# Residual MLP plus routed experts, twice, with attention between, over 4096 tokens

A Trainium2 kernel in raw Bass, and a series of changes to it. Each change is traced through the code, then its result is given.

The 4096 tokens are handled as eight chunks of 512 rows (`NC` 8, four tiles of 128 each), and every engine runs its own program, ordered against the others by counted semaphores. For each chunk Vector's `stats_of` makes mean and variance. Pool's `norm` then makes the reciprocal deviation, writes the normalised rows to `y_all` and rewrites `x_all` through `lin`. Tensor's `turn` transposes the rows into `m.side`, Scalar's `aT_of` moves them to `aT_all`, and `route`, `logits_of`, `th_of` and `mix_of` make the routing values. Apart from Pool's and the first calls for chunk 0, these calls sit in numbered slots, `norms(c)`, beside the eight steps of MLP turn `c`; turn `c`, from 0 to 2, prepares chunks `c * 3 + 1` to `c * 3 + 3`, as far as chunk 7, and Tensor runs `up` two steps ahead of `down`, with slot `EARLY` just before `up` step 2. In the second layer `NORMED` is 1, because chunk 0 arrives already normalised in `y`.

## The inputs

The reference program's inputs, by name, type and shape:

~~~text
L0_attn_x: float32 [2, 2048, 256]
L0_attn_Wp: float32 [256, 40]
L0_attn_bp: float32 [40]
L0_attn_Wv: float32 [256, 256]
L0_attn_Wo: float32 [256, 256]
L0_ffn_attn_nw: float32 [256]
L0_ffn_attn_nb: float32 [256]
L0_ffn_wg: float32 [256, 8]
L0_ffn_inter_w: float32 [8, 256, 1024]
L0_ffn_inter_b: float32 [8, 1024]
L0_ffn_output_w: float32 [8, 1024, 256]
L0_ffn_output_b: float32 [8, 256]
L0_ffn_res_inter_w: float32 [256, 1024]
L0_ffn_res_inter_b: float32 [1024]
L0_ffn_res_output_w: float32 [1024, 256]
L0_ffn_res_output_b: float32 [256]
L0_ffn_res_coef: float32 [256, 2]
~~~

## The kernel

This version passes the check below. Parts that the changes do not touch are left out, as marked.

~~~python
from contextlib import ExitStack
from collections import namedtuple
from math import sqrt
import concourse.bass as bass
from concourse import mybir
F32, F32R, F16, I32, U32 = (mybir.dt.float32, mybir.dt.float32r, mybir.dt.float16, mybir.dt.int32,
                            mybir.dt.uint32)
ALU = mybir.AluOpType
ACT = mybir.ActivationFunctionType
AX = mybir.AxisListType.X
P = 128
D = 256
KD = D // P
BATCH, SEQ = 2, 2048
TOKENS = BATCH * SEQ
NT = TOKENS // P
TT = 4
CH = TT * P
NC = TOKENS // CH
INTER = 1024
NK = INTER // P
NE = 8
CAP = TOKENS // NE
assert CAP == CH
NG = NE + 2
LN_EPS, FFN_EPS = 1e-5, 1e-12
H, DEPTH, DH = 8, 5, 32
NF = 2 ** DEPTH
ROW = D + 2
HG = 4
QC = SEQ // CH
MASKED = -30000.0
UP_BANKS = 2
H_RING, HS_RING = 2, 4
AHEAD = 2
EARLY = -1
LATE = (2, 1)
LAST = NC + NE - 1
Programs = namedtuple("Programs", "sync gpsimd vector scalar tensor sems mlp")
def subset_coefficient(m):
    return sum(0.5 ** d for d in range(max(m, 1), DEPTH + 1)) / DEPTH
def whole(ap, n):
    return ap.rearrange("(a n) -> a n", a=1).to_broadcast([n, ap.shape[0]])
def macaron(nc, x, Wp, bp, Wv, Wo, nw, nb, wg, inter_w, inter_b, output_w, output_b,
            res_inter_w, res_inter_b, res_output_w, res_output_b, res_coef, out):
    x_tiles = x.rearrange("b (t p) d -> p (b t) d", p=P)
    slots_in = nc.dram_tensor("slots_in", [2 * TOKENS, ROW], F32).ap()
    moe_rows = nc.dram_tensor("moe_rows", [TOKENS + CAP, D], F32).ap()
    with ExitStack() as top:
        def sb(name, shape, dt=F32):
            return top.enter_context(nc.sbuf_tensor(name, shape, dt))
# ... lines 52 to 67 left out
        x_in = [top.enter_context(nc.semaphore(f"x_in{i}")) for i in range(3)]
        w1_in = top.enter_context(nc.semaphore("w1_in"))
# ... lines 70 to 89 left out
            def _(sp):
                ffn.sync(sp)
                attention.sync(sp)
            @block.gpsimd
            def _(pool):
                ffn.gpsimd(pool)
                attention.gpsimd(pool)
            @block.vector
            def _(dve):
                beside, rest = attention.vector(dve)
                ffn.vector(dve, beside)
                rest()
            @block.scalar
            def _(act):
                beside, rest = attention.scalar(act)
                ffn.scalar(act, beside)
                rest()
            @block.tensor
            def _(pe):
                beside, rest = attention.tensor(pe)
                ffn.tensor(pe, beside)
                rest()
def load_x(nc, mem, sp, x_tiles, x_in, c):
    rows = slice(c * TT, (c + 1) * TT)
    sp.dma_start(mem["x_all"][:, rows, :], x_tiles[:, rows, :]).then_inc(x_in[min(c, 2)], 16)
def constants(nc, mem, wg, res_coef, nw, nb, inter_b, res_inter_b, res_inter_w, x_tiles, x_in, w1_in):
    id32, id16, mask16, before16 = mem["id32"], mem["id16"], mem["mask16"], mem["before16"]
    NV = NE * NK + NK + 2 * KD
    with ExitStack() as ctx:
        rows = ctx.enter_context(nc.sbuf_tensor("vec_rows", [NV, P], F32))
        ids = ctx.enter_context(nc.sbuf_tensor("token_ids", [P, NT], I32))
        ranks = ctx.enter_context(nc.sbuf_tensor("rank_ids", [P, NE], I32))
        vec_ps = ctx.enter_context(nc.psum_tensor("vec_ps", [P, NV], F32))
        loaded = ctx.enter_context(nc.semaphore("c_loaded"))
        filled = ctx.enter_context(nc.semaphore("c_filled"))
        made = ctx.enter_context(nc.semaphore("c_made"))
        turned = ctx.enter_context(nc.semaphore("c_turned"))
        block = ctx.enter_context(nc.Block())
        @block.sync
        def _(sp):
            n0 = NE * NK
            load_x(nc, mem, sp, x_tiles, x_in, 0)
            sp.dma_start(rows[0:n0, :], inter_b.rearrange("e (k p) -> (e k) p", p=P)).then_inc(loaded, 16)
            sp.dma_start(rows[n0:n0 + NK, :], res_inter_b.rearrange("(k p) -> k p", p=P)).then_inc(loaded, 16)
            sp.dma_start(rows[n0 + NK:n0 + NK + KD, :], nw.rearrange("(k p) -> k p", p=P)).then_inc(loaded, 16)
            sp.dma_start(rows[n0 + NK + KD:NV, :], nb.rearrange("(k p) -> k p", p=P)).then_inc(loaded, 16)
            with nc.allow_non_contiguous_dma("router weights, once"):
                sp.dma_start(mem["wgc"][:, :, 0:NE], wg.rearrange("(k p) e -> p k e", p=P)).then_inc(loaded, 16)
# ... lines 138 to 166 left out
        def _(pe):
            pe.wait_ge(filled, 6)
            pe.wait_ge(loaded, 96)
            nc.tensor.transpose(vec_ps[:], rows[:], id32[0:NV, 0:NV]).then_inc(turned, 1)
        @block.vector
        def _(dve):
            dve.wait_ge(turned, 1)
            nc.vector.tensor_copy(mem["vecT"][:], vec_ps[:]).then_inc(made, 1)
class Mlp:
    def __init__(self, nc, ctx, sems, tag):
        def sb(name, shape, dt=F32):
            return ctx.enter_context(nc.sbuf_tensor(f"{tag}_{name}", shape, dt))
        def sem(name):
            return sems.enter_context(nc.semaphore(f"{tag}_{name}"))
# ... lines 181 to 184 left out
        self.up_ps = [ctx.enter_context(nc.psum_tensor(f"{tag}_up{i}", [P, CH], F32)) for i in range(UP_BANKS)]
        self.down_ps = [ctx.enter_context(nc.psum_tensor(f"{tag}_down{i}", [P, CH], F32)) for i in range(TT)]
        self.side = [ctx.enter_context(nc.psum_tensor(f"{tag}_side{i}", [P, CH], F32)) for i in range(2)]
# ... lines 188 to 194 left out
    def split_x_hi(self, dve, c, source):
        if not (isinstance(c, int) and c == 0):
            dve.wait_ge(self.up_done, c * NK)
        self.nc.vector.tensor_copy(self.x_hi[:], source).then_inc(self.x_hid, 1)
    def split_x_lo(self, dve, c, source):
        dve.wait_ge(self.x_hid, c + 1)
        self.nc.vector.tensor_tensor(self.x_lo[:], source, self.x_hi[:], ALU.subtract).then_inc(self.x_split, 1)
    def up(self, pe, c, k, w1_hi, w1_lo, first):
        nc = self.nc
# ... lines 204 to 223 left out
    def split_h(self, dve, c, k, first):
# ... lines 225 to 228 left out
        h, hi, lo = self.h[:, k % H_RING, :], self.h_hi[:, k % HS_RING, :], self.h_lo[:, k % HS_RING, :]
        nc.vector.tensor_tensor(lo, h, hi, ALU.subtract).then_inc(self.h_split, 1)
    def down(self, pe, c, k, w2_hi, w2_lo, first):
        nc = self.nc
# ... lines 233 to 243 left out
    def tensor_chunk(self, pe, c, weights, first=False, beside=None):
        for s in range(NK + AHEAD):
            if beside and s == UP_BANKS and EARLY in beside:
                beside[EARLY]()
            if s < NK:
                w1_hi, w1_lo, _, _ = weights(pe, s, True)
                self.up(pe, c, s, w1_hi, w1_lo, first)
            if s >= AHEAD:
                k = s - AHEAD
                _, _, w2_hi, w2_lo = weights(pe, k, False)
                self.down(pe, c, k, w2_hi, w2_lo, first)
                if beside and k in beside:
                    beside[k]()
def split_sems(ctx, nc, tag, names):
    return {n: ctx.enter_context(nc.semaphore(f"{tag}_{n}")) for n in names.split()}
def wait_carried(nc, dve, scratch, sem, value):
    dve.wait_ge(sem, value)
    nc.vector.memset(scratch, 0.0)
W_RING, W_AHEAD = 8, 4
class ExpertFeed:
    WEIGHT_CHUNKS = NC // 2
    ROW_CHUNKS = NC // 2 + -(-TT * ROW // (KD * CH))
# ... lines 266 to 277 left out
    def load_half(self, sp, e, half, sem, value):
        HALF = NK // 2
        sp.wait_ge(sem, value)
        sp.dma_start(self.raw1[:, half], self.w1_rows[e, :, :, half * HALF * P:(half + 1) * HALF * P]).then_inc(self.w_in[half], 16)
        sp.dma_start(self.raw2[:, half], self.w2_rows[e, :, half * HALF:(half + 1) * HALF, :]).then_inc(self.w_in[half], 16)
    def load_rows(self, sp, e, waits):
        for sem, value in waits:
            sp.wait_ge(sem, value)
        sp.dma_start(self.rows, self.in_rows[e]).then_inc(self.rows_in, 16)
def ffn_programs(nc, ctx, sems, mem, layer, x_tiles, x_in, res_w1, res_w2, res_b2, inter_w, output_w, output_b, slots_in,
                 moe_rows, out, w1_in):
    last_layer = layer == 1
    NORMED = layer
# ... lines 291 to 294 left out
    def sb(name, shape, dt=F32):
        return ctx.enter_context(nc.sbuf_tensor(f"{tag}_{name}", shape, dt))
# ... lines 297 to 307 left out
    with nc.sbuf_tensor(f"{tag}_y_all", [P, NT, ROW], F32) as y_all:
# ... lines 309 to 336 left out
    eb2_in = [sems.enter_context(nc.semaphore(f"{tag}_eb2_in{i}")) for i in range(2)]
    e_in = [sems.enter_context(nc.semaphore(f"{tag}_e_in{i}")) for i in range(2)]
# ... lines 339 to 342 left out
    w_in = [w1_in] + [sems.enter_context(nc.semaphore(f"{tag}_w_in{i}")) for i in range(1, 3)]
    NB = NE * NK + NK
# ... lines 345 to 347 left out
    def sync(sp):
# ... lines 349 to 356 left out
        for rows, width, done in ((slots_in, ROW, "zeroed"),) + (((moe_rows, D, "moe_zeroed"),) if layer == 0 else ()):
            for i in range(TOKENS // CH):
                sp.dma_start(rows[i * CH:(i + 1) * CH, :].rearrange("(p a) d -> p a d", a=TT),
                             zeros[:, 0:width].unsqueeze(1).to_broadcast([P, TT, width])).then_inc(s[done], 16)
        def store_x(c, at, after=None):
            if last_layer:
                sp.wait_ge(s["updated"], c + 1 if after is None else after)
                sp.dma_start(out[at:at + CH, :].rearrange("(t p) d -> p t d", p=P),
                             x_all[:, c * TT:(c + 1) * TT, :]).then_inc(s["x_out"], 16)
        def load_eb2(e, half):
            sp.dma_start(eb2[:, half, :], output_b[e].rearrange("(a n) -> a n", a=1).to_broadcast([P, D])).then_inc(eb2_in[half], 16)
        HALF = NK // 2
# ... lines 369 to 371 left out
        if last_layer:
            sp.wait_ge(s["x_made"], NC)
        store_x(NC - 1, (NC - 1) * CH, 4)
        for half in range(2):
# ... lines 376 to 389 left out
                sp.wait_ge(m.evacuated, first_late + (e - 1))
                load_eb2(e, half)
                feed.load_half(sp, e, 1, s["e_split"], (e - 1) * NK + 2 * HALF)
        if last_layer:
            rows = out[(NC - 1) * CH:NC * CH, :].rearrange("(t p) d -> p t d", p=P)
            sp.wait_ge(s["stored"], 16 * TT * NE)
            sp.dma_start(y[:], rows).then_inc(s["last_in"], 16)
            for half in range(2):
                at = slice(half * TT // 2, (half + 1) * TT // 2)
                sp.wait_ge(s["updated"], NC - 1 + half + 1)
                sp.dma_start(rows[:, at, :], y[:, at, :]).then_inc(s["last_out"], 16)
            sp.wait_ge(s["last_out"], 32)
    def gpsimd(pool):
        nc.gpsimd.memset(zeros[:], 0.0).then_inc(s["zeros_ready"], 1)
        nc.gpsimd.tensor_scalar(y_all[:, :, D], mem["spare"][:], 1.0 - TOKENS, None, ALU.add)
        def norm(a):
            mean, r = mv[:, a % 2, :, 0], rstd[:, a % 2]
            rows = slice(a * TT, (a + 1) * TT)
            if a < NORMED:
                nc.gpsimd.tensor_copy(y_all[:, rows, 0:D], y[:])
            else:
                pool.wait_ge(s["var_ready"], a + 1 - NORMED)
                nc.gpsimd.tensor_tensor(r.rearrange("p a t -> p (a t)"), var[:, a % 2].rearrange("p a t -> p (a t)"),
                                        mem["minus_half"][:], ALU.pow).then_inc(s["rstd_ready"], 1)
                pool.wait_ge(s["rstd_ready"], a + 1 - NORMED)
                for t in range(TT):
                    i = nc.gpsimd.tensor_scalar(y_all[:, a * TT + t, 0:D], x_all[:, a * TT + t, :], mean[:, t:t + 1],
                                                r[:, 1, t:t + 1], ALU.subtract, ALU.mult)
                i.then_inc(s["y_ready"], 1)
            nc.gpsimd.tensor_scalar(lin[:, 0, :], r[:, 0, :], 0.5, 1.0, ALU.mult, ALU.add)
            nc.gpsimd.tensor_tensor(lin[:, 1, :], mean, r[:, 0, :], ALU.mult).then_inc(s["lin_ready"], 1)
            pool.wait_ge(s["lin_ready"], a * 2 + 1)
            nc.gpsimd.tensor_scalar(lin[:, 1, :], lin[:, 1, :], -0.5, None, ALU.mult).then_inc(s["lin_ready"], 1)
            pool.wait_ge(s["lin_ready"], a * 2 + 2)
            for t in range(TT):
                i = nc.gpsimd.tensor_scalar(x_all[:, a * TT + t, :], x_all[:, a * TT + t, :], lin[:, 0, t:t + 1],
                                            lin[:, 1, t:t + 1], ALU.mult, ALU.add)
            i.then_inc(s["x_made"], 1)
        for a in range(NC):
            norm(a)
        pool.wait_ge(s["x_made"], NC)
        pool.wait_ge(s["scatter_ready"], 1)
        pool.wait_ge(s["zeroed"], 16 * (TOKENS // CH))
        for t in range(NT):
            nc.gpsimd.indirect_dma_start(
                out=slots_in, out_offset=bass.IndirectOffsetOnAxis(ap=scatter_at[:, t:t + 1], axis=0),
                in_=y_all[:, t, :], in_offset=None).then_inc(s["scattered"], 16)
        pool.wait_ge(s["scattered"], 16 * NT)
        def give_back(e, first=False):
            if not first:
                pool.wait_ge(s["idled"], e)
            pool.wait_ge(s["to_ready"], e + 1)
            pool.wait_ge(s["done_ready"], e + 1)
            nc.gpsimd.tensor_tensor(pool_idle[:], mem["minus_half"][:, 0:1], mem["minus_half"][:, 0:1],
                                    ALU.mult).then_inc(s["idled"], 1)
            for t in range(TT):
                nc.gpsimd.indirect_dma_start(
                    out=to_rows, out_offset=bass.IndirectOffsetOnAxis(ap=to[:, t:t + 1], axis=0),
                    in_=part[:, t, :], in_offset=None, **how).then_inc(s["stored"], 16)
        how = dict(compute_op=ALU.add) if last_layer else {}
        if last_layer:
            pool.wait_ge(s["x_out"], 16 * (NC + 1))
        else:
            pool.wait_ge(s["moe_zeroed"], 16 * (TOKENS // CH))
        give_back(0, first=True)
        with pool.Fori(1, NE) as e:
            give_back(e)
        pool.wait_ge(s["stored"], 16 * TT * NE)
    def vector(dve, beside=None):
        v = nc.vector
        def stats_of(a):
            if not NORMED and a in (1, 2):
                dve.wait_ge(x_in[a], 16 if a == 1 else 16 * (NC - 2))
            if a >= 2:
                dve.wait_ge(s["x_made"], a - 1)
            n = (a - NORMED) * 2
            for t in range(TT):
                i = v.bn_stats(stats[:, t, :], x_all[:, a * TT + t, :])
            i.then_inc(s["stat_chain"], 1)
            wait_carried(nc, dve, idle[:], s["stat_chain"], n + 1)
            for t in range(TT):
                i = v.bn_aggr(mv[:, a % 2, t, :], stats[:, t, :])
            i.then_inc(s["stat_chain"], 1)
            dve.wait_ge(s["stat_chain"], n + 2)
            v.tensor_scalar(var[:, a % 2, 0, :], mv[:, a % 2, :, 1], LN_EPS, None, ALU.add)
            v.tensor_scalar(var[:, a % 2, 1, :], mv[:, a % 2, :, 1], 1.0 + FFN_EPS, FFN_EPS * LN_EPS, ALU.mult,
                            ALU.add).then_inc(s["var_ready"], 1)
        def logits_of(a):
            dve.wait_ge(s["logits_done"], a + 1)
            v.tensor_copy(logits[:, bass.ds(a * TT, TT), :],
                          m.side[0][:, 0:TT * NG].rearrange("p (t g) -> p t g", g=NG)).then_inc(s["logits_read"], 1)
            dve.wait_ge(s["logits_read"], a + 1)
            v.tensor_tensor(dif[:], logits[:, bass.ds(a * TT, TT), NE], logits[:, bass.ds(a * TT, TT), NE + 1],
                            ALU.subtract).then_inc(s["dif_ready"], 1)
        def mix_of(a):
            dve.wait_ge(s["th_ready"], a + 1)
            v.tensor_scalar(c0[:, bass.ds(a * TT, TT)], th[:], 0.25, 0.25, ALU.mult, ALU.add)
            v.tensor_scalar(c1[:, bass.ds(a * TT, TT)], th[:], -0.25, 0.25, ALU.mult, ALU.add)
        def empty(c, turn):
            if turn > c:
                dve.wait_ge(s["stored"], 16 * TT * NE)
            if turn == 0:
                dve.wait_ge(s["b2_in"], 16)
            dve.wait_ge(m.down_done, turn * NK + NK)
            for t in range(TT):
                i = v.tensor_tensor(part[:, t, :], m.down_ps[t][:, 0:D], b2[:], ALU.add)
            i.then_inc(m.evacuated, 1)
            dve.wait_ge(m.evacuated, turn + 1)
            dve.wait_ge(s["x_made"], c + 1)
            for t in range(TT):
                i = v.scalar_tensor_tensor(x_all[:, c * TT + t, :], part[:, t, :], c0[:, c * TT + t:c * TT + t + 1],
                                           x_all[:, c * TT + t, :], ALU.mult, ALU.add)
            i.then_inc(s["updated"], 1)
        def empty_last():
            c, half = NC - 1, TT // 2
            dve.wait_ge(s["stored"], 16 * TT * NE)
            if last_layer:
                dve.wait_ge(s["last_in"], 16)
            dve.wait_ge(m.down_done, LAST * NK + NK)
            for n in range(2):
                for t in range(n * half, (n + 1) * half):
                    i = v.tensor_tensor(part[:, t, :], m.down_ps[t][:, 0:D], b2[:], ALU.add)
                i.then_inc(m.evacuated, 1)
                dve.wait_ge(m.evacuated, LAST + n + 1)
                for t in range(n * half, (n + 1) * half):
                    x = y[:, t, :] if last_layer else x_all[:, c * TT + t, :]
                    i = v.scalar_tensor_tensor(x, part[:, t, :], c0[:, c * TT + t:c * TT + t + 1], x, ALU.mult, ALU.add)
                i.then_inc(s["updated"], 1)
        def rows_T(c):
            return aT_all[:, NC - 1 - c]
        def mlp(c, beside=None, turn=None):
            turn = c if turn is None else turn
            for k in range(NK):
                if k == NK - 1:
                    dve.wait_ge(s["aT_all_ready"], c + 2)
                    m.split_x_hi(dve, turn + 1, rows_T(c + 1))
                m.split_h(dve, turn, k, turn == 0)
                if k == NK - 1:
                    m.split_x_lo(dve, turn + 1, rows_T(c + 1))
                for f in (beside or {}).get(k, ()):
                    f()
            empty(c, turn)
        def mlp_before_experts(c, beside, after):
            for k in range(NK):
                m.split_h(dve, c, k, False)
                for f in beside.get(k, ()):
                    f()
            dve.wait_ge(s["e_aT_ready"], 1)
            m.split_x_hi(dve, c + 1, aT[:])
            m.split_x_lo(dve, c + 1, aT[:])
            for f in after:
                f()
            empty(c, c)
        def mlp_last(beside):
            for k in range(NK):
                m.split_h(dve, LAST, k, False)
                for f in beside.get(k, ()):
                    f()
            empty_last()
        def norms(c):
            a, b, d = c * 3 + 1, c * 3 + 2, c * 3 + 3
            at = {0: [lambda: logits_of(d - 3), lambda: stats_of(a)], 2: [lambda: mix_of(d - 3)],
                  5: [lambda: logits_of(a)], 6: [lambda: mix_of(a)]}
            if c:
                at[0].insert(0, lambda: mix_of(b - 3))
            if b < NC:
                at[3] = [lambda: stats_of(b)]
                at[7] = [lambda: logits_of(b)]
                at[5].append(lambda: stats_of(d))
            return at
        if not NORMED:
            dve.wait_ge(x_in[0], 16)
            stats_of(0)
        for i, (parts, raw) in enumerate(pieces):
            dve.wait_ge(s["w_hid"], i + 1)
            v.tensor_tensor(parts[1], raw, parts[0], ALU.subtract).then_inc(s["w_split"], 1)
            if i == 0:
                dve.wait_ge(s["aT_all_ready"], 1)
                m.split_x_hi(dve, 0, rows_T(0))
                m.split_x_lo(dve, 0, rows_T(0))
        mlp(0, norms(0))
        chain = [0]
        def link(i):
            chain[0] += 1
            i.then_inc(s["gate"], 1)
            dve.wait_ge(s["gate"], chain[0])
        rank = mem["rank"][:].unsqueeze(1).to_broadcast([P, NT, NE])
        gates = logits[:, :, 0:NE]
        def bc_e(ap):
            return ap.unsqueeze(2).to_broadcast([P, ap.shape[1], NE])
        def choose():
            link(v.tensor_reduce(top[:], gates, AX, ALU.max))
            v.tensor_tensor(lm[:], gates, bc_e(top[:]), ALU.subtract).then_inc(s["lm_ready"], 1)
            link(v.tensor_tensor(eq[:], gates, bc_e(top[:]), ALU.is_equal))
            link(v.tensor_tensor(eq[:], eq[:], rank, ALU.mult))
            link(v.tensor_reduce(best[:], eq[:], AX, ALU.max))
            link(v.tensor_tensor(hot[:], rank, bc_e(best[:]), ALU.is_equal))
            v.tensor_copy(hot16[:], hot[:]).then_inc(s["hot_ready"], 1)
            link(v.tensor_scalar(base[:], best[:], float(-CAP), float(NE * CAP), ALU.mult, ALU.add))
        def place():
            dve.wait_ge(s["counted"], 1)
# ... lines 591 to 609 left out
        def weigh():
            dve.wait_ge(s["ex_ready"], 1)
            link(v.tensor_reduce(t0[:], ex[:], AX, ALU.add))
            link(v.reciprocal(rec[:], t0[:]))
            v.tensor_tensor(y_all[:, :, D + 1], rec[:], c1[:], ALU.mult).then_inc(s["scatter_ready"], 1)
        def also(at, more):
            return {k: at.get(k, []) + more.get(k, []) for k in set(at) | set(more)}
        mlp(1, norms(1))
# ... lines 618 to 621 left out
        def split_w(e, k):
            HALF = NK // 2
# ... lines 624 to 632 left out
            v.tensor_tensor(ew1[1][:, r, :, :], a1, ew1[0][:, r, :, :], ALU.subtract)
            v.tensor_tensor(ew2[1][:, r, :], a2, ew2[0][:, r, :], ALU.subtract).then_inc(s["e_split"], 1)
        def tokens_of(e):
            dve.wait_ge(feed.rows_in, (e + 1) * 16)
# ... lines 637 to 640 left out
            v.scalar_tensor_tensor(vacant[:], mem["spare"][:, 0:TT], 1.0, vacant[:], ALU.add,
                                   ALU.mult).then_inc(s["token_chain"], 1)
            dve.wait_ge(s["token_chain"], e * 2 + 2)
            v.scalar_tensor_tensor(token[:], marks, -1.0, vacant[:], ALU.add, ALU.add).then_inc(s["token_read"], 1)
# ... lines 645 to 677 left out
        def first_weights(k):
            if k == 0:
                dve.wait_ge(s["scattered"], 16 * NT)
            split_w(0, k)
# ... lines 682 to 691 left out
    def scalar(act, beside=None):
        def aT_of(a):
            act.wait_ge(s["turned"], a + 1)
            for kd in range(KD):
                i = nc.scalar.activation(aT_all[:, NC - 1 - a, kd, :], m.side[kd][:], ACT.Identity,
                                         bias=shift[kd], scale=gain[kd])
            i.then_inc(s["aT_all_ready"], 1)
        def th_of(a):
            act.wait_ge(s["dif_ready"], a + 1)
            nc.scalar.activation(th[:], dif[:], ACT.Tanh, scale=0.5).then_inc(s["th_ready"], 1)
        def mlp(turn, beside=None):
            for k in range(NK):
                m.gelu(act, turn, k, b1[k], turn == 0)
                for f in (beside or {}).get(k, ()):
                    f()
        def norms(c):
            a, b, d = c * 3 + 1, c * 3 + 2, c * 3 + 3
            at = {2: [lambda: th_of(d - 3)], 4: [lambda: aT_of(a)], 6: [lambda: th_of(a)]}
            if c:
                at[0] = [lambda: th_of(b - 3)]
            if b < NC:
                at[6].append(lambda: aT_of(b))
                at[7] = [lambda: aT_of(d)]
            return at
        def ex_of():
            act.wait_ge(s["lm_ready"], 1)
            nc.scalar.activation(ex[:], lm[:], ACT.Exp).then_inc(s["ex_ready"], 1)
        for i, (parts, raw) in enumerate(pieces):
            act.wait_ge(w_in[i], 16)
            nc.scalar.copy(parts[0], raw).then_inc(s["w_hid"], 1)
            if i == 0:
                aT_of(0)
        mlp(0, norms(0))
        mlp(1, norms(1))
        mlp(2, norms(2))
        mlp(3, {0: [ex_of]})
        for c in range(4, first_late - 1):
            mlp(c)
        def slots_T(e, first=False):
            act.wait_ge(s["e_turned"], e + 1)
            if not first:
                act.wait_ge(m.x_split, e + first_late)
            for kd in range(KD):
                i = nc.scalar.activation(aT[:, kd, :], m.side[kd][:], ACT.Identity, bias=shift[kd], scale=gain[kd])
            i.then_inc(s["e_aT_ready"], 1)
        def expert(e, last=False):
            for k in range(NK):
                m.gelu(act, e + first_late, k, vecT[:, bass.ds(e * NK + k, 1)], False)
                if k == 4 and not last:
                    slots_T(e + 1)
# ... lines 742 to 747 left out
    def tensor(pe, beside=None):
        def turn(a):
            if a >= NORMED:
                pe.wait_ge(s["y_ready"], a + 1 - NORMED)
            if a:
                pe.wait_ge(s["aT_all_ready"], a)
                pe.wait_ge(s["dif_ready"], a)
            for kd in range(KD):
                for t in range(TT):
                    rows = y[:, t, :] if a < NORMED else y_all[:, a * TT + t, :]
                    i = nc.tensor.transpose(m.side[kd][:, t * P:(t + 1) * P], rows[:, kd * P:(kd + 1) * P], mem["id32"][:])
            i.then_inc(s["turned"], 1)
        def route(a):
            pe.wait_ge(s["aT_all_ready"], a + 1)
            for t in range(TT):
                for kd in range(KD):
                    i = nc.tensor.matmul(m.side[0][:, t * NG:(t + 1) * NG], aT_all[:, NC - 1 - a, kd, t * P:(t + 1) * P],
                                         wgc[:, kd, :], start=(kd == 0), stop=(kd == KD - 1))
            i.then_inc(s["logits_done"], 1)
        def count():
            pe.wait_ge(s["hot_ready"], 1)
            hot_et = hot16[:].rearrange("p t e -> p e t")
            for k, sums in enumerate((mem["before16"], mem["ones16"])):
                i = nc.tensor.matmul(m.side[1][:, k * NE * NT:(k + 1) * NE * NT].rearrange("p (e t) -> p e t", e=NE),
                                     sums[:], hot_et, start=True, stop=True)
            i.then_inc(s["counted"], 1)
        def weights(pe, k, is_up, first=False):
            if first and k in ((0, NK // 2) if is_up else (0,)):
                pe.wait_ge(s["w_split"], (1 if k == 0 else 3) if is_up else 2)
            n = slice(k * P, (k + 1) * P)
            return (lambda kd: w1[0][:, kd, n]), (lambda kd: w1[1][:, kd, n]), w2[0][:, k, :], w2[1][:, k, :]
        def norms(c):
            a, b, d = c * 3 + 1, c * 3 + 2, c * 3 + 3
            at = {EARLY: lambda: route(d - 3), 2: lambda: turn(a), 3: lambda: route(a)}
            if b < NC:
                at.update({4: lambda: turn(b), 5: lambda: route(b), 7: lambda: turn(d)})
            return at
        turn(0)
        m.tensor_chunk(pe, 0, lambda pe, k, is_up: weights(pe, k, is_up, True), True, norms(0))
        m.tensor_chunk(pe, 1, weights, False, norms(1))
        m.tensor_chunk(pe, 2, weights, False, {**norms(2), 7: count})
        for c in range(3, first_late - 1):
            m.tensor_chunk(pe, c, weights)
        def turn_slots(e, first=False):
            pe.wait_ge(feed.rows_in, (e + 1) * 16)
            if not first:
                pe.wait_ge(s["e_aT_ready"], e)
            for kd in range(KD):
                for t in range(TT):
                    i = nc.tensor.transpose(m.side[kd][:, t * P:(t + 1) * P], feed.rows[:, t, kd * P:(kd + 1) * P],
                                            mem["id32"][:])
            i.then_inc(s["e_turned"], 1)
        def expert(e, last=False):
            def expert_weights(pe, k, is_up):
                r = k % W_RING
                if is_up:
                    pe.wait_ge(s["e_split"], e * NK + (k + 1))
                return (lambda kd: ew1[0][:, r, kd, :]), (lambda kd: ew1[1][:, r, kd, :]), ew2[0][:, r, :], ew2[1][:, r, :]
            m.tensor_chunk(pe, e + first_late, expert_weights, False, None if last else {EARLY: lambda: turn_slots(e + 1)})
        m.tensor_chunk(pe, first_late - 1, weights, False, {6: lambda: turn_slots(0, True)})
        with pe.Fori(0, NE - 1) as e:
            expert(e)
# ... lines 810 to 813 left out
NPROJ = D + H * DEPTH
V_RING = SEQ // P + 2 * TT
PRODUCTS = ((0, 0), (0, 1), (1, 0))
NG2, NP2 = H // HG, HG // 2
STEPS = [(c, g, j) for c in range(QC) for g in range(NG2) for j in range(TT * (c + 1))]
NSTEP = len(STEPS)
P_RING = 5
TURNS = TT * 16
def first_step(c):
    return next(i for i, q in enumerate(STEPS) if q[0] == c)
def last_step_of_tile(tile):
    return max(i for i, q in enumerate(STEPS) if q[2] == tile)
def summed_pair(c, j):
    return c > 0 and j < TT * c + 2
BESIDE = [
# ... lines 829 to 843 left out
PIECES = [
# ... lines 845 to 875 left out
def attention_programs(nc, ctx, sems, mem, ffn, Wp, bp, Wv, Wo, moe_rows):
    x_all = mem["x_all"]
    def sb(name, shape, dt=F32):
        return ctx.enter_context(nc.sbuf_tensor(f"a_{name}", shape, dt))
    def ps(name, shape):
        return ctx.enter_context(nc.psum_tensor(f"a_{name}", shape, F32))
# ... lines 882 to 888 left out
    KT = [early_keys[:, 0], early_keys[:, 1], late_keys[:, 0], late_keys[:, 1]]
    QT = sb("QT", [P, 2, H, CH], F16)
    V = sb("V", [P, V_RING, D])
# ... lines 892 to 903 left out
    S = [ps(f"S{i}", [P, 2, CH]) for i in range(NP2)]
# ... lines 905 to 911 left out
    moe_in = [sems.enter_context(nc.semaphore(f"a_moe_in{i}")) for i in range(3)]
    s_done = [sems.enter_context(nc.semaphore(f"a_s_done{i}")) for i in range(NP2)]
    exp_done = [sems.enter_context(nc.semaphore(f"a_exp_done{i}")) for i in range(NP2)]
    steps = [(b, c, g, j) for b in range(BATCH) for c, g, j in STEPS]
    NS = len(steps)
    def start_of(n):
        return n // QC * NSTEP + first_step(n % QC)
    def group_of(q):
        b, c, g, _ = steps[q]
        return (b * QC + c) * NG2 + g
    def lo_of(q):
        _, c, _, j = steps[q]
        return max(j - TT * c, 0) * P
# ... lines 925 to 939 left out
    def v_tile(n, t):
        return (n * TT + t) % V_RING
# ... lines 942 to 946 left out
    def kept_number(n, g):
        return n // QC * NG2 + g
    def tanh_at(n):
        return read_in[n] * 2 + 3
    def sync(sp):
        def moe_chunk(n):
            return moe_rows[n * CH:(n + 1) * CH, :].rearrange("(t p) d -> p t d", p=P)
        def load_moe(n):
            sp.wait_ge(s["combined"], 1 if n == 3 else n)
            sp.dma_start(moe[:], moe_chunk(n)).then_inc(moe_in[0], 16)
# ... lines 957 to 991 left out
        for n in range(5, NC):
            turn_features(n)
    def gpsimd(pool):
        nc.gpsimd.memset(coef[:, 0:1], sqrt(subset_coefficient(0)))
        for m in range(1, DEPTH + 1):
            i = nc.gpsimd.memset(coef[:, 2 ** (m - 1):2 ** m], sqrt(subset_coefficient(m)))
        nc.gpsimd.memset(mono[:, :, 0:1], 1.0).then_inc(s["mono_one"], 1)
        def power(n):
            pool.wait_ge(s["var_ready"], n + 1)
            nc.gpsimd.tensor_tensor(rstd, var, mem["minus_half"][:, 0:TT], ALU.pow).then_inc(s["rstd_ready"], 1)
        def next_power():
            pool.wait_ge(s["var_ready"], NC + 1)
            nc.gpsimd.tensor_tensor(rstd2.rearrange("p a t -> p (a t)"), var2.rearrange("p a t -> p (a t)"),
                                    mem["minus_half"][:], ALU.pow).then_inc(s["rstd_ready"], 1)
        def one_again(n):
            if n + 1 < NC:
                pool.wait_ge(s["mono_used"], n + 1)
                nc.gpsimd.memset(mono[:, :, 0:1], 1.0).then_inc(s["mono_one"], 1)
        power(0)
        power(1)
        one_again(0)
        power(2)
        one_again(1)
        for m in range(NS // 2):
            for what, *args in pieces.get(m, ()):
                if what == "stats":
                    power(*args)
                elif what == "next_stats":
                    next_power()
                elif what == "low":
                    one_again(*args)
    def tensor(pe):
        def turn(n, kd, bank):
            pe.wait_ge(s["y_ready"], n + 1)
            for t in range(TT):
                i = nc.tensor.transpose(bank[:, t * P:(t + 1) * P], y[:, t, kd * P:(kd + 1) * P], mem["id32"][:])
            i.then_inc(s["turned"], 1)
# ... lines 1029 to 1054 left out
        def turn_early(n):
            if n:
                pe.wait_ge(s["v_read"], n * TT)
            for kd in range(KD):
                turn(n, kd, early_banks[kd])
# ... lines 1060 to 1153 left out
    def scalar(act):
        def yT_of(n, kd, bank):
            act.wait_ge(s["turned"], n * KD + kd + 1)
            nc.scalar.copy(yT[:, kd, :], bank[:, 0:CH]).then_inc(s["yT_ready"], 1)
# ... lines 1158 to 1165 left out
        def early_values(n, half):
            t = n * TT + half * 2
            act.wait_ge(s["proj_done"], t + 2)
            nc.scalar.copy(V[:, t:t + 2, :].rearrange("p t d -> p (t d)"), early_banks[half][:]).then_inc(s["v_read"], 2)
        def early_yT(n):
            for kd in range(KD):
                yT_of(n, kd, early_banks[kd])
        def th_of(n):
            act.wait_ge(s["z_read"], (n + 1) * TT)
            nc.scalar.activation(th[:], z[:], ACT.Tanh, scale=0.5).then_inc(s["th_ready"], 1)
# ... lines 1176 to 1185 left out
        def exps(q, hp):
            lo = lo_of(q)
            act.wait_ge(s_done[hp], q + 1)
            slot_free(q, hp)
            nc.scalar.activation(probs[:, q % P_RING, hp * 2:hp * 2 + 2, lo:CH], S[hp][:, :, lo:CH],
                                 ACT.Exp).then_inc(exp_done[hp], 1)
        def read_denominators(G):
            act.wait_ge(s["den_done"], ones_number[ones_of_group[G][-1]] + 1)
            if G >= NG2:
                act.wait_ge(s["ctx_ready"], G - NG2 + 1)
            nc.scalar.copy(dd[:, G % NG2, :], dn[:]).then_inc(s["dd_ready"], 1)
        def rest():
# ... lines 1198 to 1201 left out
            for q in range(NS):
                for hp in range(NP2):
                    exps(q, hp)
                G = group_of(q)
# ... lines 1206 to 1218 left out
    def vector(dve):
        v = nc.vector
        CHAIN, FCHAIN = 2, DEPTH + 2
        def stats_of(rows, k):
            for t in range(TT):
                i = v.bn_stats(stats[:, t, :], x_all[:, rows * TT + t, :])
            i.then_inc(s["chain"], 1)
            dve.wait_ge(s["chain"], k * CHAIN + 1)
            for t in range(TT):
                i = v.bn_aggr(mv[:, t, :], stats[:, t, :])
            i.then_inc(s["chain"], 1)
            dve.wait_ge(s["chain"], k * CHAIN + 2)
        def next_stats():
            dve.wait_ge(s["added"], 2)
            stats_of(0, NC)
            v.tensor_scalar(var2[:, 0, :], mv[:, :, 1], LN_EPS, None, ALU.add)
            v.tensor_scalar(var2[:, 1, :], mv[:, :, 1], 1.0 + FFN_EPS, FFN_EPS * LN_EPS, ALU.mult,
                            ALU.add).then_inc(s["var_ready"], 1)
        def next_norm():
            dve.wait_ge(s["rstd_ready"], NC + 1)
            dve.wait_ge(s["turned"], NC * KD)
            for t in range(TT):
                v.tensor_scalar(y[:, t, :], x_all[:, t, :], mv[:, t, 0:1], rstd2[:, 1, t:t + 1],
                                ALU.subtract, ALU.mult)
        def combine(n):
            dve.wait_ge(moe_in[n if n in (1, 2) else 0], 16 * (1 if n < 3 else n - 1))
            dve.wait_ge(ffn.sems["updated"], n + (1 if n < NC - 1 else 2))
            rows = x_all[:, n * TT:(n + 1) * TT, :]
            add = early_moe.get(n, moe[:])
            v.tensor_tensor(rows, rows, add, ALU.add).then_inc(s["combined"], 1)
        def stats_(n):
            dve.wait_ge(s["combined"], n + 1)
            stats_of(n, n)
            v.tensor_scalar(var, mv[:, :, 1], LN_EPS, None, ALU.add).then_inc(s["var_ready"], 1)
        def norm(n):
            dve.wait_ge(s["rstd_ready"], n + 1)
            if n:
                dve.wait_ge(s["turned"], n * KD)
            for t in range(TT):
                i = v.tensor_scalar(y[:, t, :], x_all[:, n * TT + t, :], mv[:, t, 0:1], rstd[:, t:t + 1],
                                    ALU.subtract, ALU.mult)
            i.then_inc(s["y_ready"], 1)
        def split_wo():
            dve.wait_ge(s["w_in"], 64)
            v.tensor_copy(wo[0][:], raw_o).then_inc(s["wo_hid"], 1)
            dve.wait_ge(s["wo_hid"], 1)
            v.tensor_tensor(wo[1][:], raw_o, wo[0][:], ALU.subtract).then_inc(s["wo_split"], 1)
        def early_read(n):
            if n == 0:
# ... lines 1268 to 1273 left out
        def read(n, t):
            if t == 0:
                dve.wait_ge(s["th_ready"], n)
            dve.wait_ge(s["v_read"], n * TT + t + 1)
            v.tensor_tensor(z[:, t, :], misc[:, D:NPROJ], bpb[:], ALU.add).then_inc(s["z_read"], 1)
        def link(n, k, i):
            i.then_inc(s["f_chain"], 1)
            dve.wait_ge(s["f_chain"], n * FCHAIN + k + 1)
# ... lines 1282 to 1290 left out
        def high_of(n):
            if n:
                dve.wait_ge(s["kT_done"], n * TURNS)
            link(n, DEPTH + 1, v.tensor_copy(Kf[:, :, 0:NF], mono[:]))
        def low_of(n):
            i = v.tensor_tensor(Kf[:, :, NF:2 * NF], mono[:], Kf[:, :, 0:NF], ALU.subtract)
            i.then_inc(s["mono_used"], 1)
            dve.wait_ge(s["mono_used"], n + 1)
            v.tensor_copy(Kf[:, :, 2 * NF:4 * NF], Kf[:, :, 0:2 * NF]).then_inc(s["kf_ready"], 1)
# ... lines 1300 to 1306 left out
        def keep(n, g):
            G = n * NG2 + g
            dve.wait_ge(s["pv_done"], last_of[G] + 1)
            v.tensor_copy(kept[:], cx[G % 2][:]).then_inc(s["cx_kept"], 1)
            dve.wait_ge(s["cx_kept"], kept_number(n, g) + 1)
        def recip(n, g, half):
            dve.wait_ge(s["dd_ready"], n * NG2 + g + 1)
            q = slice(half * CH // 2, (half + 1) * CH // 2)
            v.reciprocal(dd[:, g, q], dd[:, g, q]).then_inc(s["norm_chain"], 1)
        def divide(n, g, half=None):
            G = n * NG2 + g
# ... lines 1318 to 1322 left out
            else:
                dve.wait_ge(s["pv_done"], last_of[G] + 1)
                source = cx[G % 2]
            v.tensor_tensor(dd[:, g, q], source[:, q], dd[:, g, q], ALU.mult).then_inc(s["divided"], 1)
            dve.wait_ge(s["divided"], done + 1)
            if n:
# ... lines 1329 to 1331 left out
            v.tensor_tensor(ctx_parts[1][:, g, q], dd[:, g, q], ctx_parts[0][:, g, q],
                            ALU.subtract).then_inc(s["ctx_ready"], 1)
        def add(n, half, bank=None):
            if bank is None:
                bank = misc
            dve.wait_ge(s["wo_done"], n * 2 + half + 1)
            rows = x_all[:, n * TT + 2 * half:n * TT + 2 * half + 2, :]
            v.tensor_tensor(rows, rows, bank[:, 0:CH].rearrange("p (t d) -> p t d", d=D), ALU.add).then_inc(s["added"], 1)
        def sums(q):
            for hp in range(NP2):
# ... lines 1342 to 1367 left out
        def begin(what, *args):
            return lambda: what(*args)
# ... lines 1370 to 1375 left out
_INS = ["L0_attn_x", "L0_attn_Wp", "L0_attn_bp", "L0_attn_Wv", "L0_attn_Wo", "L0_ffn_attn_nw", "L0_ffn_attn_nb",
        "L0_ffn_wg", "L0_ffn_inter_w", "L0_ffn_inter_b", "L0_ffn_output_w", "L0_ffn_output_b",
        "L0_ffn_res_inter_w", "L0_ffn_res_inter_b", "L0_ffn_res_output_w", "L0_ffn_res_output_b", "L0_ffn_res_coef"]
def kernel(**inputs):
# ... lines 1380 to 1385 left out
    for name in _INS:
        a = _np.ascontiguousarray(inputs[name])
        arrays[f"in_{name}"] = a
        args.append(nc.dram_tensor(f"in_{name}", a.shape, _mybir.dt.from_np(a.dtype), kind="ExternalInput").ap())
    args.append(nc.dram_tensor("out_0", (TOKENS + CAP, D), _mybir.dt.from_np(_np.dtype("float32")),
# ... lines 1391 to 1395 left out
~~~

## The check

Each version is built for the chip and then run in the instruction-level simulator with its race detector on. The run must end, and the outputs must be finite and agree with the reference within bounds. A version can fail by a data race (a PSUM bank conflict among them), a semaphore race, a deadlock, NaN or inf, wrong values, a read of memory that it has not written, or a refusal by the build. The simulator fills memory that was never written with NaN and refuses most reads of bytes that still belong to an earlier tile.

## Change 1, to the kernel above

~~~diff
--- before.py
+++ after.py
@@ -402,22 +402,20 @@
     def gpsimd(pool):
         nc.gpsimd.memset(zeros[:], 0.0).then_inc(s["zeros_ready"], 1)
         nc.gpsimd.tensor_scalar(y_all[:, :, D], mem["spare"][:], 1.0 - TOKENS, None, ALU.add)
-        def norm(a):
-            mean, r = mv[:, a % 2, :, 0], rstd[:, a % 2]
-            rows = slice(a * TT, (a + 1) * TT)
+        def power(a):
+            pool.wait_ge(s["var_ready"], a + 1 - NORMED)
+            nc.gpsimd.tensor_tensor(rstd[:, a % 2].rearrange("p a t -> p (a t)"), var[:, a % 2].rearrange("p a t -> p (a t)"),
+                                    mem["minus_half"][:], ALU.pow).then_inc(s["rstd_ready"], 1)
+        def x_of(a):
+            mean, r = mv[:, a % 2, :, 0], rstd[:, a % 2, 0, :]
             if a < NORMED:
-                nc.gpsimd.tensor_copy(y_all[:, rows, 0:D], y[:])
+                nc.gpsimd.tensor_copy(y_all[:, a * TT:(a + 1) * TT, 0:D], y[:])
             else:
-                pool.wait_ge(s["var_ready"], a + 1 - NORMED)
-                nc.gpsimd.tensor_tensor(r.rearrange("p a t -> p (a t)"), var[:, a % 2].rearrange("p a t -> p (a t)"),
-                                        mem["minus_half"][:], ALU.pow).then_inc(s["rstd_ready"], 1)
-                pool.wait_ge(s["rstd_ready"], a + 1 - NORMED)
-                for t in range(TT):
-                    i = nc.gpsimd.tensor_scalar(y_all[:, a * TT + t, 0:D], x_all[:, a * TT + t, :], mean[:, t:t + 1],
-                                                r[:, 1, t:t + 1], ALU.subtract, ALU.mult)
-                i.then_inc(s["y_ready"], 1)
-            nc.gpsimd.tensor_scalar(lin[:, 0, :], r[:, 0, :], 0.5, 1.0, ALU.mult, ALU.add)
-            nc.gpsimd.tensor_tensor(lin[:, 1, :], mean, r[:, 0, :], ALU.mult).then_inc(s["lin_ready"], 1)
+                pool.wait_ge(s["y_ready"], a + 1 - NORMED)
+            if a:
+                pool.wait_ge(s["x_made"], a)
+            nc.gpsimd.tensor_scalar(lin[:, 0, :], r, 0.5, 1.0, ALU.mult, ALU.add)
+            nc.gpsimd.tensor_tensor(lin[:, 1, :], mean, r, ALU.mult).then_inc(s["lin_ready"], 1)
             pool.wait_ge(s["lin_ready"], a * 2 + 1)
             nc.gpsimd.tensor_scalar(lin[:, 1, :], lin[:, 1, :], -0.5, None, ALU.mult).then_inc(s["lin_ready"], 1)
             pool.wait_ge(s["lin_ready"], a * 2 + 2)
@@ -425,8 +423,12 @@
                 i = nc.gpsimd.tensor_scalar(x_all[:, a * TT + t, :], x_all[:, a * TT + t, :], lin[:, 0, t:t + 1],
                                             lin[:, 1, t:t + 1], ALU.mult, ALU.add)
             i.then_inc(s["x_made"], 1)
-        for a in range(NC):
-            norm(a)
+        if not NORMED:
+            power(0)
+        for a in range(1, NC):
+            power(a)
+            x_of(a - 1)
+        x_of(NC - 1)
         pool.wait_ge(s["x_made"], NC)
         pool.wait_ge(s["scatter_ready"], 1)
         pool.wait_ge(s["zeroed"], 16 * (TOKENS // CH))
@@ -474,6 +476,12 @@
             v.tensor_scalar(var[:, a % 2, 0, :], mv[:, a % 2, :, 1], LN_EPS, None, ALU.add)
             v.tensor_scalar(var[:, a % 2, 1, :], mv[:, a % 2, :, 1], 1.0 + FFN_EPS, FFN_EPS * LN_EPS, ALU.mult,
                             ALU.add).then_inc(s["var_ready"], 1)
+        def y_of(a):
+            dve.wait_ge(s["rstd_ready"], a + 1 - NORMED)
+            for t in range(TT):
+                i = v.tensor_scalar(y_all[:, a * TT + t, 0:D], x_all[:, a * TT + t, :], mv[:, a % 2, t, 0:1],
+                                    rstd[:, a % 2, 1, t:t + 1], ALU.subtract, ALU.mult)
+            i.then_inc(s["y_ready"], 1)
         def logits_of(a):
             dve.wait_ge(s["logits_done"], a + 1)
             v.tensor_copy(logits[:, bass.ds(a * TT, TT), :],
@@ -548,18 +556,20 @@
             empty_last()
         def norms(c):
             a, b, d = c * 3 + 1, c * 3 + 2, c * 3 + 3
-            at = {0: [lambda: logits_of(d - 3), lambda: stats_of(a)], 2: [lambda: mix_of(d - 3)],
-                  5: [lambda: logits_of(a)], 6: [lambda: mix_of(a)]}
+            at = {0: [lambda: stats_of(a)], 2: [lambda: logits_of(d - 3), lambda: y_of(a)],
+                  3: [], 4: [lambda: mix_of(d - 3)], 5: [lambda: logits_of(a)], 6: [lambda: mix_of(a)]}
             if c:
                 at[0].insert(0, lambda: mix_of(b - 3))
             if b < NC:
-                at[3] = [lambda: stats_of(b)]
-                at[7] = [lambda: logits_of(b)]
+                at[3].append(lambda: stats_of(b))
+                at[4].append(lambda: y_of(b))
                 at[5].append(lambda: stats_of(d))
+                at[7] = [lambda: logits_of(b), lambda: y_of(d)]
             return at
         if not NORMED:
             dve.wait_ge(x_in[0], 16)
             stats_of(0)
+            y_of(0)
         for i, (parts, raw) in enumerate(pieces):
             dve.wait_ge(s["w_hid"], i + 1)
             v.tensor_tensor(parts[1], raw, parts[0], ALU.subtract).then_inc(s["w_split"], 1)
@@ -778,9 +788,11 @@
             return (lambda kd: w1[0][:, kd, n]), (lambda kd: w1[1][:, kd, n]), w2[0][:, k, :], w2[1][:, k, :]
         def norms(c):
             a, b, d = c * 3 + 1, c * 3 + 2, c * 3 + 3
-            at = {EARLY: lambda: route(d - 3), 2: lambda: turn(a), 3: lambda: route(a)}
+            at = {0: lambda: route(d - 3), 2: lambda: turn(a), 3: lambda: route(a)}
+            if c:
+                at[EARLY] = lambda: turn(d - 3)
             if b < NC:
-                at.update({4: lambda: turn(b), 5: lambda: route(b), 7: lambda: turn(d)})
+                at.update({4: lambda: turn(b), 5: lambda: route(b)})
             return at
         turn(0)
         m.tensor_chunk(pe, 0, lambda pe, k, is_up: weights(pe, k, is_up, True), True, norms(0))
~~~

The change moves the normalised rows of `y_all` from the Pool's `norm` to a new Vector `y_of`, splits the rest into `power` and `x_of`, and shifts several `norms` slots on Vector and Tensor. Two things are to be checked: whether `lin`, `x_all` and the halves of `mv`, `rstd` and `var` are rewritten only after their last readers, and whether `y_ready`, `turned` and `aT_all_ready` form no cycle.

Past chunk 0, `x_of(a)` waits for `x_made` at `a`; that increment is on the last `x_all` write of `x_of(a - 1)`, the last reader of `lin`. From chunk `NORMED` on it waits for `y_ready` at `a + 1 - NORMED`, so `y_of(a)` has read `x_all`. `stats_of(a)` waits for `x_made` at `a - 1`: `x_of(a - 2)`, and before it `y_of(a - 2)`, are done, and half `a % 2` of `mv` and `var` is free. `power(a)` follows `stats_of(a)` through `var_ready`, so the `rstd` half is free too.

Vector issues each `y_of(a)` before `stats_of(a + 1)`, and Pool issues `power(a + 1)` before `x_of(a)`, so these waits point back only. `turn(2)`, behind `up` step 6, needs Vector slots 4 and 5.

`turn(3)` at `EARLY` of turn 1 needs `y_of(3)` and `logits_of(2)` in Vector slot 7 and `aT_of(2)` in Scalar slot 6, all of turn 0. `up` steps 0 and 1 before it follow `m.gelu` 6 and 7, which Scalar issues ahead of `aT_of(3)`. `route(3)` in slot 0 follows `aT_of(3)`. Chunk 6 has this order in turns 1 and 2. The waits form no cycle.

Verdict: it passes the check.

Result: the version passed the check.

## Change 2, on top of change 1

~~~diff
--- before.py
+++ after.py
@@ -412,8 +412,6 @@
                 nc.gpsimd.tensor_copy(y_all[:, a * TT:(a + 1) * TT, 0:D], y[:])
             else:
                 pool.wait_ge(s["y_ready"], a + 1 - NORMED)
-            if a:
-                pool.wait_ge(s["x_made"], a)
             nc.gpsimd.tensor_scalar(lin[:, 0, :], r, 0.5, 1.0, ALU.mult, ALU.add)
             nc.gpsimd.tensor_tensor(lin[:, 1, :], mean, r, ALU.mult).then_inc(s["lin_ready"], 1)
             pool.wait_ge(s["lin_ready"], a * 2 + 1)
@@ -716,12 +714,12 @@
                     f()
         def norms(c):
             a, b, d = c * 3 + 1, c * 3 + 2, c * 3 + 3
-            at = {2: [lambda: th_of(d - 3)], 4: [lambda: aT_of(a)], 6: [lambda: th_of(a)]}
+            at = {3: [lambda: th_of(d - 3)], 4: [lambda: aT_of(a)], 6: [lambda: th_of(a)]}
             if c:
                 at[0] = [lambda: th_of(b - 3)]
+                at[1] = [lambda: aT_of(d - 3)]
             if b < NC:
                 at[6].append(lambda: aT_of(b))
-                at[7] = [lambda: aT_of(d)]
             return at
         def ex_of():
             act.wait_ge(s["lm_ready"], 1)
~~~

The change removes the `x_made` wait at the head of `x_of` and, in the Scalar's `norms`, moves `th_of(d - 3)` to slot 3 and `aT_of` of the third chunk into slot 1 of the next turn. Two things are to be checked: whether every `x_of`, the last included, rewrites `lin` only after the preceding one has read it, and whether `route(d - 3)` can always obtain `aT_all_ready`.

Each `x_of` writes `lin`, and its four `x_all` instructions read it; only the last raises `x_made`. In the first layer, for `a` from 1 to 6, `power(a + 1)` stands ahead of `x_of(a)` on Pool. It waits for `var_ready` from `stats_of(a + 1)`, which waited for `x_made` at `a`, so the reads in `x_of(a - 1)` are done. No `power` stands between `x_of(NC - 2)` and `x_of(NC - 1)`. That call waits for `y_ready` at 8 from `y_of(7)`, behind `stats_of(7)`, which waited for `x_made` at 6 only: `x_of(5)`. The `lin_ready` waits in `x_of(6)` end at 14, before its reads. Nothing orders the new `lin[:, 0, :]` after them.

`route(3)` in Tensor slot 0 of turn 1 needs `aT_of(3)`, behind `m.gelu` 0 and 1, whose `up` steps precede `turn(3)` at `EARLY`. That place holds, so the run reaches the unordered write.

By the Trainium skill's "GPSIMD Engine Reference" a core serves the same sixteen partitions of both instructions, one after the other. A chip is not harmed; the race detector's rule is broken.

Verdict: it fails with a data race.

Result: the version failed with a data race.

~~~text
RaceCondition: Single-core race (core 0)
WRITE(f0_lin) without proper synchronization with prior op READ(f0_lin) which is Pool instruction #78, but this WRITE is only synchronized with Pool instructions through #77.
Prior Instruction I-481 :  PL TensorScalarPtr wait:S[f0_lin_ready]>=14 out=[dt.float32@x_all_set+6144:[[8192, 128], [1, 256]]] in=[dt.float32@x_all_set+6144:[[8192, 128], [1, 256]], dt.float32@f0_lin_set:[[8, 128], [1, 1]], dt.float32@f0_lin_set+4:[[8, 128], [1, 1]]] op0=AluOpType.mult reverse0=False op1=AluOpType.add reverse1=False apply_transpose=False is_tensor_scalar_addr=False is_scalar_tensor_tensor=False is_tensor_tensor_scan=False negate_second_output=False 
[cut]
~~~

## Change 3, on top of change 1

~~~diff
--- before.py
+++ after.py
@@ -569,7 +569,6 @@
         if not NORMED:
             dve.wait_ge(x_in[0], 16)
             stats_of(0)
-            y_of(0)
         for i, (parts, raw) in enumerate(pieces):
             dve.wait_ge(s["w_hid"], i + 1)
             v.tensor_tensor(parts[1], raw, parts[0], ALU.subtract).then_inc(s["w_split"], 1)
@@ -716,12 +715,12 @@
                     f()
         def norms(c):
             a, b, d = c * 3 + 1, c * 3 + 2, c * 3 + 3
-            at = {2: [lambda: th_of(d - 3)], 4: [lambda: aT_of(a)], 6: [lambda: th_of(a)]}
+            at = {3: [lambda: th_of(d - 3)], 4: [lambda: aT_of(a)], 6: [lambda: th_of(a)]}
             if c:
                 at[0] = [lambda: th_of(b - 3)]
+                at[1] = [lambda: aT_of(d - 3)]
             if b < NC:
                 at[6].append(lambda: aT_of(b))
-                at[7] = [lambda: aT_of(d)]
             return at
         def ex_of():
             act.wait_ge(s["lm_ready"], 1)
~~~

The change drops the `y_of(0)` call that follows `stats_of(0)` on Vector and, in the Scalar's `norms`, moves `th_of(d - 3)` to slot 3 and `aT_of` of the third chunk into slot 1 of the next turn. Two things are to be checked: whether `aT_of(d - 3)` in its new slot still precedes everything that needs its `aT_all_ready`, and whether `turn(0)` obtains its `y_ready` in both layers.

In turns 1 and 2, `aT_of(d - 3)` follows `m.gelu` of step 1 and waits for `turned` at `d - 2`. Its `turn(d - 3)` stands at Tensor's `EARLY`, behind `up` steps 0 and 1 of that turn. The users come later: `route(d - 3)` in slot 0 and `turn(a)` in slot 2. Vector's `dve.wait_ge(s["aT_all_ready"], c + 2)` asks for only 3 in turn 1. `th_of(d - 3)` in slot 3 follows `logits_of(d - 3)` in Vector slot 2. This place is in order.

With `NORMED` 1, `turn(0)` reads `y` and waits for no `y_ready`. With `NORMED` 0 it waits for 1. Among the layer's programs only `y_of` raises its `y_ready`, and the first call left is `y_of(1)`, in Vector slot 2 of `mlp(0, norms(0))`.

Ahead of that, at `i == 0` of the `pieces` loop, Vector waits for `aT_all_ready` at 1. Scalar raises it in `aT_of(0)`, which waits for `turned` at 1, and `turn(0)` raises that. Tensor waits for Vector, Vector for Scalar, Scalar for Tensor, with all three counts at 0. Pool stops too: `power(1)` needs `stats_of(1)`, behind the same Vector wait.

Verdict: it deadlocks.

Result: the version deadlocked.

~~~text
DeadlockException: Deadlock detected!
simulate(): machine quiescent with 51 timeline(s) still parked — deadlock:
  core 0 I-143: parked on SemWait { wait: SyncWait { sync_type: semaphore, id: 109, ant_name: Some("f0_x_split"), wait_mode: sem_ge_imm, wait_value: Some(4), wait_reg: None }, receive_overhead_ns: 0 }
  core 0 I-16228: parked on DeviceAcquire { device: Engine { engine: Activation, component: WAIT_STAGE }, role: OTHER, parts: DeviceParts { mask: 65535, mode: 0 } }
  core 0 I-2715: parked on SemWait { wait: SyncWait { sync_type: semaphore, id: 119, ant_name: Some("f0_turned"), wait_mode: sem_ge_imm, wait_value: Some(1), wait_reg: None }, receive_overhead_ns: 8 }
  core 0 I-2716: parked on DeviceAcquire { device: Engine { engine: Activation, component: WAIT_STAGE }, role: OTHER, parts: DeviceParts { mask: 65535, mode: 0 } }
[cut]
~~~

## Change 4, on top of change 1

~~~diff
--- before.py
+++ after.py
@@ -716,12 +716,12 @@
                     f()
         def norms(c):
             a, b, d = c * 3 + 1, c * 3 + 2, c * 3 + 3
-            at = {2: [lambda: th_of(d - 3)], 4: [lambda: aT_of(a)], 6: [lambda: th_of(a)]}
+            at = {3: [lambda: th_of(d - 3)], 4: [lambda: aT_of(a)], 6: [lambda: th_of(a)]}
             if c:
                 at[0] = [lambda: th_of(b - 3)]
+                at[1] = [lambda: aT_of(d - 3)]
             if b < NC:
                 at[6].append(lambda: aT_of(b))
-                at[7] = [lambda: aT_of(d)]
             return at
         def ex_of():
             act.wait_ge(s["lm_ready"], 1)
@@ -788,11 +788,9 @@
             return (lambda kd: w1[0][:, kd, n]), (lambda kd: w1[1][:, kd, n]), w2[0][:, k, :], w2[1][:, k, :]
         def norms(c):
             a, b, d = c * 3 + 1, c * 3 + 2, c * 3 + 3
-            at = {0: lambda: route(d - 3), 2: lambda: turn(a), 3: lambda: route(a)}
-            if c:
-                at[EARLY] = lambda: turn(d - 3)
+            at = {EARLY: lambda: route(d - 3), 2: lambda: turn(a), 3: lambda: route(a)}
             if b < NC:
-                at.update({4: lambda: turn(b), 5: lambda: route(b)})
+                at.update({4: lambda: turn(b), 5: lambda: route(b), 7: lambda: turn(d)})
             return at
         turn(0)
         m.tensor_chunk(pe, 0, lambda pe, k, is_up: weights(pe, k, is_up, True), True, norms(0))
~~~

The change returns the Tensor's `turn(d)` to slot 7 and `route(d - 3)` to `EARLY`, and moves the Scalar's `aT_of` of that chunk to slot 1 of the next turn and `th_of(d - 3)` to slot 3. Two things are to be checked: whether `route(d - 3)` at `EARLY` waits only on Scalar work reachable with the `up` steps already issued, and whether `m.side` is rewritten only after `aT_of` and `logits_of` read it.

`route(0)` at `EARLY` of turn 0 needs `aT_all_ready` at 1, which Scalar raises before its first `mlp`. `turn(3)` stands in slot 7 of turn 0. It needs `y_of(3)` and `logits_of(2)` from Vector slot 7 and `aT_of(2)` from Scalar slot 6, whose `up` steps are all issued. In turn 1, `EARLY` comes at `s == UP_BANKS`, so `up` steps 0 and 1 precede `route(3)`, which waits for `aT_all_ready` at 4. Scalar reaches `aT_of(3)` after `m.gelu` 0 and 1 and `th_of(2)`, whose `dif_ready` at 3 came from `logits_of(2)`. None of these needs `up` step 2. `th_of(3)` in slot 3 follows `logits_of(3)` in Vector slot 2 and precedes `mix_of(3)` in slot 4. Chunk 6 has this order in turns 1 and 2.

`turn(a)` rewrites both `m.side` banks after `aT_all_ready` and `dif_ready` reach `a`. The first means that `aT_of(a - 1)` has read both banks; the second follows `logits_read`, so `logits_of(a - 1)` has read bank 0. `route(a)` writes bank 0 after `aT_all_ready` reaches `a + 1`, hence after `aT_of(a)`. Each rewrite has its readers behind it.

Verdict: it passes the check.

Result: the version passed the check.
